# A change to a kernel

A Trainium2 kernel in raw Bass. Each change is traced through the code before it is run; then its result is given, and at the end why.

## The inputs

From the reference program:

~~~python
kernel_name = 'mk_xattn_seq_d2_seqx_r8_e5b3ff'
~~~

The reference program's inputs, by name, type and shape:

~~~text
x: float32 [8, 56, 256]
ctx_2048: float32 [8, 1500, 256]
mask_BxS2_bf1: bool [8, 1500]
L0_xattn_ln1_scale: float32 [256]
L0_xattn_ln1_offset: float32 [256]
L0_xattn_wq1: float32 [256, 2048]
L0_xattn_bq1: float32 [2048]
L0_xattn_wk1: float32 [256, 2048]
L0_xattn_bk1: float32 [2048]
L0_xattn_wv1: float32 [256, 2048]
L0_xattn_bv1: float32 [2048]
L0_xattn_wo1: float32 [2048, 256]
L0_xattn_bo1: float32 [256]
L0_xattn_bias_k1: float32 [1, 1, 16, 128]
L0_xattn_bias_v1: float32 [1, 1, 16, 128]
L0_xattn_ln2_scale: float32 [256]
L0_xattn_ln2_offset: float32 [256]
L0_xattn_wq2: float32 [256, 2048]
L0_xattn_bq2: float32 [2048]
L0_xattn_wk2: float32 [256, 2048]
L0_xattn_bk2: float32 [2048]
L0_xattn_wv2: float32 [256, 2048]
L0_xattn_bv2: float32 [2048]
L0_xattn_wo2: float32 [2048, 256]
L0_xattn_bo2: float32 [256]
L0_xattn_bias_k2: float32 [1, 1, 16, 128]
L0_xattn_bias_v2: float32 [1, 1, 16, 128]
L0_xattn_ln_mlp_scale: float32 [256]
L0_xattn_ln_mlp_offset: float32 [256]
L0_xattn_w_fc1: float32 [256, 1024]
L0_xattn_b_fc1: float32 [1024]
L0_xattn_w_fc2: float32 [1024, 256]
L0_xattn_b_fc2: float32 [256]
L1_xattn_Wq: float32 [256, 256]
L1_xattn_Wk: float32 [256, 256]
L1_xattn_Wv: float32 [256, 256]
L1_xattn_Wo: float32 [256, 256]
L1_xattn_ln_gamma: float32 [256]
L1_xattn_ln_beta: float32 [256]
L1_xattn_gate: float32 [1]
~~~

## The kernel

This version passes the check below. Parts that the changes do not touch are left out, as marked.

~~~python
from contextlib import ExitStack
import concourse.bass as bass
from concourse import mybir
ALU = mybir.AluOpType
ACT = mybir.ActivationFunctionType
F32 = mybir.dt.float32
F16 = mybir.dt.float16
BF16 = mybir.dt.bfloat16
U8 = mybir.dt.uint8
AX_X = mybir.AxisListType.X
B, Q, D, T, H, F = 8, 56, 256, 1500, 16, 1024
P = 128
DC = D // P
NQ = B * Q
R = H * Q
RT = R // P
# ... lines 17 to 19 left out
TILES = B * RT
QP = NQ // 4
NB = 3
CW = T // NB
TPB = NT // NB
# ... lines 25 to 52 left out
WINDOWS = [sorted({r // WR for r in (s * P, s * P + P - 1)}) for s in range(RT)]
# ... lines 54 to 71 left out
def build(nc, x_t, ctx_nat, ctx_t, ctx_p, mask, pack, vrows, gate, wq, wk, wv, wo, wkv2, wq2, wo2, w1, w2, scratch, out):
    es = ExitStack()
    with es:
        def sb(name, shape, dt=F32):
            return es.enter_context(nc.sbuf_tensor(name, shape, dt))
        def sem(name):
            return es.enter_context(nc.semaphore(name))
# ... lines 79 to 85 left out
        core = sb("core", [P, (VSLOTS + KSLOTS) * UNIT // 2 + probT_bytes // 4])
# ... lines 87 to 112 left out
        nmax = core[:, at:at + 2].rearrange("p (i n) -> p i n", i=2)
# ... lines 114 to 140 left out
        tokrow = rowbuf[:, 0:R].bitcast(F16).rearrange("p (i r) -> p i r", i=2)
# ... lines 142 to 148 left out
        one = sb("one", [P, 1], F16)
        epsc = sb("epsc", [P, 2])
        warm = sb("warm", [P, 1])
        mx3 = sb("mx3", [P, 2, 4])
# ... lines 153 to 176 left out
        SC = es.enter_context(nc.psum_tensor("SC", [P, 6 * 512], F32))
        S = [SC[:, i * 512:(i + 1) * 512] for i in range(NB)]
        TB = [SC[:, i * 512:(i + 1) * 512] for i in (3, 4)]
        M = SC[:, 5 * 512:6 * 512]
        PV = [es.enter_context(nc.psum_tensor(f"PV{i}", [P, 512], F32)) for i in range(2)]
        rs = S[0][:, 8:8 + NQ]
        VAR = [S[0], TB[0]]
# ... lines 184 to 233 left out
        h_ready = sem("h_ready")
        x_ready = sem("x_ready")
        q_mm = sem("q_mm")
        qp_mm = sem("qp_mm")
        qp_hi = sem("qp_hi")
        qp_lo = sem("qp_lo")
        tok_scores = sem("tok_scores")
        tok_ready = sem("tok_ready")
        tokrow_full = [sem(f"tokrow_full{k}") for k in range(2)]
        split_hi = sem("split_hi")
        m_mm = sem("m_mm")
        m_hi = sem("m_hi")
        m_lo = sem("m_lo")
        w_hi = sem("w_hi")
        w_lo = sem("w_lo")
        in_qo = sem("in_qo")
        aq_mm = sem("aq_mm")
        aq_hi = sem("aq_hi")
        aq_lo = sem("aq_lo")
        qbd_ready = sem("qbd_ready")
        mask_sum = sem("mask_sum")
# ... lines 255 to 260 stand in the diff
        pv_done = sem("pv_done")
        ph_hi = sem("ph_hi")
        ph_lo = sem("ph_lo")
        pth_full = [sem(f"pth_full{k}") for k in range(2)]
        ptl_full = [sem(f"ptl_full{k}") for k in range(2)]
        av_hi = sem("av_hi")
        av_lo = sem("av_lo")
        av_full = [sem(f"av_full{k}") for k in range(2)]
        rinv_ready = sem("rinv_ready")
        scale_ready = sem("scale_ready")
        ptok_done = sem("ptok_done")
        tok_turned = sem("tok_turned")
        tok_moved = sem("tok_moved")
        tok_out = sem("tok_out")
        tok_in = sem("tok_in")
        ptok_hi = sem("ptok_hi")
        ptok_pad = sem("ptok_pad")
        ptok_ready = sem("ptok_ready")
        tok_hi = sem("tok_hi")
        stats_done = sem("stats_done")
        ln_step = sem("ln_step")
        ln_step2 = sem("ln_step2")
# ... lines 283 to 294 left out
        q_lo = sem("q_lo")
# ... lines 296 to 307 left out
        W_Q, W_O = [], []
        for l in range(2):
# ... lines 310 to 313 left out
            W_O.append(len(chunks))
# ... lines 315 to 334 left out
        def slot_units(y):
            b, s = divmod(y, RT)
            return [NT * (b + 1) + j for j in SLOT_UNITS[s] if 0 <= y and NT * (b + 1) + j < NT * B]
        def at_slot(table, y):
            b, s = divmod(y, RT)
            if s not in table:
                return None
            back, w = table[s]
            return (b + back, w) if 0 <= b + back < B else None
        def unit_bank(n, y):
            if n < FIRST_MLP_UNIT:
                return (M, S[1], PV[0][:, :], PV[1][:, :])[n % 4]
            if n < PRE_UNITS:
                return (M, S[1])[n % 2]
            return (TB + [M])[n % NB]
        def unit_out(n, half):
            v, k = n % VSLOTS * UNIT, (VSLOTS + n % KSLOTS) * UNIT
            both = core16[:, v:v + 2 * (k - v)].rearrange("p (i n) -> p i n", i=2)[:, :, 0:UNIT]
            return both.rearrange("p i (h s d) -> p i h s d", h=H, s=2)[:, :, :, half, :]
        def unit_in(bank):
            return bank.rearrange("p (i h d) -> p i h d", i=2, h=H)
        def values(n, w):
            v = n % VSLOTS * UNIT
            return core16[:, v + w * P:v + (w + 1) * P]
        def scores_of(y):
            return SC[:, 0:T]
        def col(name, c):
            a = PACK[name] + c
            return pk[:, a:a + 1]
        SETS = ((S[0], S[1], S[2]), (TB[0], TB[1], M))
# ... lines 365 to 373 stand in the diff
        @block.sync
        def _(sp):
            def weights(lo, hi):
                for n in range(lo, hi):
                    if n >= 4:
                        sp.wait_ge(w_lo, 2 * (n - 3))
                    src = chunks[n][0]
                    sp.dma_start(wring[:, n % 4, 0:src.shape[1]], src).then_inc(w_full[n % 4], 16)
            def piece(l, b, k, natural):
                if l < 2:
                    n = 8 * (B * l + b) + (4 if natural else 0) + k
                    if n >= 4:
                        sp.wait_ge(stage_free, n - 3)
                    if B * l + b > B and not natural:
                        sp.wait_ge(stats_done, 4 * (b - 1) + k + 1)
                else:
                    sp.wait_ge(stage_free, 16 * B + 4 * b + k - 3)
                    if b == 0:
                        sp.wait_ge(stats_done, 4 * (B - 1) + k + 1)
                if natural:
                    src = ctx_nat[b, :, k * JP * D:(k + 1) * JP * D]
                    dst = stage[:, k, :]
                elif l == 2:
# ... lines 397 to 403 left out
            def token_row(l, b):
                g = B * l + b
                if g > 1:
                    sp.wait_ge(score_ready, 3 * RT * (g - 1))
                sp.wait_ge(tok_ready, l + 1)
                for n in range(4):
                    part, i = divmod(n, 2)
                    sp.dma_start(tokrow[n:n + 1, b % 2, :].rearrange("p (h q) -> p h q", h=H),
                                 tok_hl[part * H:(part + 1) * H, i, b * Q:(b + 1) * Q]).then_inc(tokrow_full[b % 2], 16)
            def mask_load(b):
                if b > 0:
                    sp.wait_ge(mask_ready, b)
                sp.dma_start(mask8[:, :], mask[b:b + 1, :].broadcast_to([P, T])).then_inc(mask_full, 16)
            def turn_high(t):
                i = t % 2
                sp.wait_ge(ph_hi, t + 1)
                if t >= 2:
                    sp.wait_ge(pv_done, t - 1)
                sp.dma_start_transpose(pT[:, i, 0:NT, :], ph[:, i, 0:TC]).then_inc(pth_full[i], 16)
            def turn_low(t):
                i = t % 2
                sp.wait_ge(ph_lo, t + 1)
                sp.dma_start_transpose(pT[:, i, NT:2 * NT, :], ph[:, i, TC:2 * TC]).then_inc(ptl_full[i], 16)
            def turn_average(t):
                g, s = divmod(t, RT)
                i = t % 2
                sp.wait_ge(av_lo, t + 1)
# ... lines 431 to 438 stand in the diff
                if s == 0 and 1 <= g and g + 1 < 2 * B + 1:
                    piece((g + 1) // B, (g + 1) % B, 3, False)
                if g == 2 * B - 1 and s == 3:
                    sp.wait_ge(pv_done, RT * g)
                    sp.dma_start(kvraw, wkv2.rearrange("p (c e) -> p c e", c=DC)).then_inc(in_kv, 16)
            def turn_keys(g):
                b, k = divmod(g, PIECES)
                sp.wait_ge(m_lo, 3 * g + 3)
                if b >= 2:
                    sp.wait_ge(as_score, RT * (b - 1))
                at = (VSLOTS + 3 * g % KSLOTS) * UNIT
                o = kst[:, b % 2, k * JP:(k + 1) * JP, :, :].rearrange("p j w t -> p (j w) t")
                sp.dma_start_transpose(o, core16[:, at:at + JP * UNIT]).then_inc(kt_full[g % 2], 16)
            def turn_audio(y):
                b, s = divmod(y, RT)
                i = y % 2
                sp.wait_ge(aph_hi, y + 1)
                if b > 0:
                    sp.wait_ge(apv_done, NW * (b - 1) + LAST_WINDOW[s] + 1)
                sp.dma_start_transpose(probT[:, 0:NT, s * P:(s + 1) * P], aph[:, i, 0:TC]).then_inc(apth_full[i], 16)
                sp.wait_ge(aph_lo, y + 1)
                sp.dma_start_transpose(probT[:, NT:2 * NT, s * P:(s + 1) * P], aph[:, i, TC:2 * TC])\
# ... lines 461 to 465 left out
                sp.wait_ge(tok_out, 16 * (l + 1))
                sp.wait_ge(ptok_pad, 1)
                for r in TOK_ROWS:
                    sp.dma_start(ptok[r:r + H, :].rearrange("p (b q) -> p b q", b=B),
                                 scratch.rearrange("(b h q) -> h b q", b=B, h=H)).then_inc(tok_in, 16)
            def attention(l):
                t0 = TILES * l
                token_row(l, 0)
                token_row(l, 1)
                for x in range(TILES + LAG + 1):
                    b, s = divmod(x, RT)
                    if 1 <= x <= TILES:
                        turn_high(t0 + x - 1)
                    if 1 <= x <= TILES:
                        turn_low(t0 + x - 1)
                    if x == TILES + LAG - 1:
                        token_probs_out(l)
                    if x == TILES + LAG:
                        token_probs_in(l)
                    if x > LAG:
                        turn_average(t0 + x - LAG - 1)
                    if x < TILES:
# ... lines 488 to 495 stand in the diff
            weights(0, 4)
            for k in range(PIECES):
                piece(0, 0, k, False)
            sp.dma_start(tg[:, 0:1], gate.broadcast_to([P, 1])).then_inc(in_gate, 16)
            weights(4, 8)
            for k in range(PIECES):
                piece(0, 0, k, True)
            for k in range(PIECES):
                piece(0, 1, k, False)
            attention(0)
            weights(W_O[0] + 4, W_O[0] + 8)
            weights(W_Q[1], W_Q[1] + 8)
            attention(1)
            piece(2, 1, 3, False)
            mask_load(0)
            sp.dma_start(wqa.rearrange("p c w e -> p (c w e)"), wq2).then_inc(in_qo, 16)
            sp.dma_start(woa.rearrange("p w e -> p (w e)"), wo2).then_inc(in_qo, 16)
            weights(W_O[1] + 4, len(chunks))
            for g in range(PIECES):
                turn_keys(g)
            for y in range(RT * B + 1):
                b, s = divmod(y, RT)
# ... lines 518 to 533 left out
        def _(pool):
# ... lines 535 to 540 left out
            nc.gpsimd.memset(one[:, :], 1.0)
# ... lines 542 to 580 left out
            def split(g, natural):
                l, b = divmod(g, B)
                par = g % 2
                if g >= 2:
                    if natural:
                        pool.wait_ge(pv_done, RT * (g - 1))
                    else:
                        pool.wait_ge(score_ready, 3 * RT * (g - 1))
                for k in range(PIECES):
# ... lines 590 to 592 left out
                    if natural:
                        src = stageN[:, k, :, :]
                        hi, lo = (nat[:, par, i, k * JP:(k + 1) * JP, :] for i in range(2))
                    else:
                        w = T * DC // PIECES
                        src = stageT[:, k, :]
                        hi, lo = (ctxT[:, par, i, k * w // T, (k * w) % T:(k * w) % T + w] for i in range(2))
# ... lines 600 to 609 left out
            def split_audio(b, k):
                if b == 0:
                    pool.wait_ge(score_ready, 3 * RT * (2 * B - 1))
# ... lines 613 to 615 left out
                if b >= 2:
                    between_tiles(RT * (b - 2) + 2 + k)
# ... lines 618 to 621 left out
            def spread_queries(b):
                if b >= 2:
                    pool.wait_ge(as_score, RT * (b - 1))
                rows = qbd[:, b % 2, :, :].rearrange("p s (w n) -> p s w n", w=NW)
                q = qhl[:, :, :, b * Q:(b + 1) * Q].rearrange("p w s q -> p s w q")
                for h in range(HW):
                    between_tiles(RT * (b - 1) + h // 2)
# ... lines 629 to 657 left out
        def _(pe):
            def mm(o, a, c, start, stop, skip=False):
                return nc.tensor.matmul(o, a, c, start=start, stop=stop, skip_group_check=skip)
            def layer_norm(n, fill):
                if n == 0:
                    pe.wait_ge(in_x, 16)
                for c in range(DC):
                    if n > 0:
                        pe.wait_ge(x_ready, DC * (n - 1) + c + 1)
                    ins = mm(S[2][:, 0:NQ], dmean[:, :], xT[:, c, :], c == 0, c == DC - 1)
# ... lines 668 to 671 left out
                for c in range(DC):
                    pe.wait_ge(sq_ready, DC * n + c + 1)
                    for j in range(NQ // QP):
                        ins = mm(VAR[c][0:QP, j:j + 1], sq[:, c, j * QP:(j + 1) * QP], dmean[:, 0:1], True, True)
# ... lines 676 to 680 left out
                for j in range(NQ // QP):
                    ins = mm(rs[:, j * QP:(j + 1) * QP], std[0:QP, 4 + j:5 + j].broadcast_to([QP, P]),
# ... lines 683 to 685 left out
            def keep_clock(count):
                for _ in range(count):
                    mm(TB[1][:, 0:P], dmean[:, :], dmean[:, :], True, True)
# ... lines 689 to 692 left out
            def mm3(o, a, c, start, stop):
                for n, (i, j) in enumerate(PASSES):
                    ins = mm(o, a(i), c(j), start and n == 0, stop and n == 2)
                return ins
            def first_product(o, n, chunk, width):
                for c in range(DC):
                    w = weights_in(chunk, c).rearrange("p s (c n) -> p s c n", c=DC)
                    pe.wait_ge(h_hi, DC * n + c + 1)
                    for i in range(2):
                        mm(o, w[:, i, c, 0:width], hT[:, 0, c, :], c == 0 and i == 0, False)
                for c in range(DC):
                    w = weights_in(chunk, c).rearrange("p s (c n) -> p s c n", c=DC)
                    pe.wait_ge(h_ready, DC * n + c + 1)
                    ins = mm(o, w[:, 0, c, 0:width], hT[:, 1, c, :], False, c == DC - 1)
                return ins
            def query_projection(l):
                def query(h):
                    if h == 0:
                        if l > 0:
                            pe.wait_ge(q_lo, H * l - 1)
                        first_product(TB[0][:, 0:NQ], l, W_Q[l], KD).then_inc(q_mm, 1)
                        return
                    if l > 0 or h >= 2:
                        pe.wait_ge(q_lo, H * l + h - 1)
                    j = h % HPC
                    for c in range(DC):
                        w = weights_in(W_Q[l] + h // HPC * 2, c).rearrange("p s (c n) -> p s c n", c=DC)
                        ins = mm3(TB[h % 2][:, 0:NQ], lambda i: w[:, i, c, j * KD:(j + 1) * KD],
                                  lambda i: hT[:, i, c, :], c == 0, c == DC - 1)
                    ins.then_inc(q_mm, 1)
                def through_keys(h):
                    w = weights_in(W_Q[l] + h // HPC * 2 + 1).rearrange("p s (j n) -> p s j n", j=HPC)
                    q = lambda i: hring[:, h % 4, i, :]
                    pe.wait_ge(q_lo, H * l + h + 1)
                    if h % 2 == 1 and h < H - 1:
                        token_score(h - 1)
# ... lines 729 to 735 stand in the diff
                def token_score(h):
                    if l == 0 and h == 0:
                        pe.wait_ge(const_ready, 4)
                    for i in range(2):
                        ins = mm(M[0:2 * H, 0:NQ], bkm[:, l, h, :, :].rearrange("p i g -> p (i g)"), hring[:, h % 4, i, :],
                                 h == 0 and i == 0, h == H - 1 and i == 1)
                    if h == H - 1:
                        ins.then_inc(tok_scores, 1)
                query(0)
                query(1)
# ... lines 746 to 766 stand in the diff
                    if x == 1 and c == 2:
                        pe.wait_ge(tok_ready, l + 1)
                    if t >= 2:
                        pe.wait_ge(exp_done, 3 * (t - 2) + c + 1)
                    bank = SETS[t % 2][c]
                    n = 0
                    for d in range(DC):
                        for qi, ci in PASSES:
# ... lines 775 to 790 stand in the diff
                if t >= 2:
                    pe.wait_ge(av_lo, t - 1)
                for j in range(NT):
                    w = width(j)
                    for ci in range(2):
                        mm(PV[i][:, 0:D], pT[0:w, i, j, :], nat[0:w, par, ci, j, :], j == 0 and ci == 0, False)
                pe.wait_ge(ptl_full[i], 16 * (t // 2 + 1))
                for j in range(NT):
                    w = width(j)
                    ins = mm(PV[i][:, 0:D], pT[0:w, i, NT + j, :], nat[0:w, par, 0, j, :], False, j == NT - 1)
                ins.then_inc(pv_done, 1)
            def attention(l):
                for x in range(1, TILES + LAG):
                    if x < TILES:
                        scores(l, x)
                    if x == TILES + LAG - 1:
                        head(l, 0)
                        pe.wait_ge(ptok_done, TILES * (l + 1))
                        nc.tensor.transpose(TB[0][0:TILES, 0:P], ptokc[:, :], ident[:, :]).then_inc(tok_turned, 1)
                        keep_clock(4)
                        for h in range(1, HEADS_IN_TAIL):
                            head(l, h)
                    if x >= LAG:
                        weigh(l, x - LAG)
            def unit(n, y):
                b, j = divmod(n, NT)
# ... lines 817 to 828 left out
                if n >= PRE_UNITS + NB:
                    pe.wait_ge(m_lo, n - 2)
                i = 0
                for d in range(DC):
                    for ai, wi in PASSES:
                        ins = mm(unit_bank(n, y), ctxA[:, ai, k, d, j % JP * P:(j % JP + 1) * P], wkv[:, wi, d, :],
# ... lines 835 to 837 left out
            def audio_scores(y):
                b, s = divmod(y, RT)
# ... lines 840 to 844 left out
                for c in range(NB):
# ... lines 846 to 851 left out
                    for w in WINDOWS[s]:
                        r0 = OFF[w] + s * P - BASE[w]
                        for i in range(2):
                            ins = mm(o, qbd[:, b % 2, i, r0:r0 + P], kst[:, b % 2, c * TPB:(c + 1) * TPB, w, :],
# ... lines 856 to 858 left out
            def audio_average(b, w):
                n = NW * b + w
                y = RT * b + FIRST_TILE[w]
# ... lines 862 to 865 left out
                for i in range(2):
                    for k in range(2):
                        pe.wait_ge((apth_full, aptl_full)[i][k], 16 * ((y + 2 - k) // 2))
                    for j in range(NT):
                        r = width(j)
                        ins = mm(PV[w % 2][:, 0:WR], values(NT * b + j, w)[0:r, :],
                                 probT[0:r, i * NT + j, w * WR:(w + 1) * WR], j == 0 and i == 0, j == NT - 1 and i == 1)
                ins.then_inc(apv_done, 1)
            def audio_attention():
                for y in range(RT * B + 3):
                    if y < RT * B:
# ... lines 877 to 883 left out
                    if y == RT * B:
                        for m in range(DC):
                            early_output(m)
            def early_output(m):
                pe.wait_ge(attn_ready, NW * (B - 1))
                for w in range(NW):
                    ins = mm(TB[m][:, 0:EARLY], woa[:, w, m * P:(m + 1) * P], attnT[:, w, 0:EARLY], w == 0, w == NW - 1)
                ins.then_inc(ew_mm, 1)
            def head(l, h):
                last = RT * (B - 1) + ((h + 1) * Q - 1) // P
# ... lines 894 to 901 left out
                for c in range(DC):
                    w = weights_in(W_O[l] + h // HPC * 2, c).rearrange("p s (c n) -> p s c n", c=DC)
                    mm3(o, lambda i: w[:, i, c, j * KD:(j + 1) * KD], lambda i: qs16[:, :, i, c, h * Q:(h + 1) * Q],
                        c == 0, False)
            def output_projection(l):
                def token_value(h):
# ... lines 908 to 910 left out
                    mm(head_bank(h)[:, 0:NQ], bvm[:, h, :], ptok16, False, True).then_inc(ah_mm, 1)
                def out(h):
                    w = weights_in(W_O[l] + h // HPC * 2 + 1).rearrange("p s (j n) -> p s j n", j=HPC)
# ... lines 914 to 916 left out
                    for c in range(DC):
                        ins = mm3(PV[c][:, 0:NQ], lambda i: w[:, i, h % HPC, c * P:(c + 1) * P],
# ... lines 919 to 925 left out
                for h in range(H):
# ... lines 927 to 931 left out
                    if l == 1 and h == 0:
# ... lines 933 to 935 left out
                        for c in range(DC):
                            ins = mm(TB[0], dmean[:, :], kvg[:, c, :], c == 0, c == DC - 1)
                        ins.then_inc(kv_mean, 1)
                    if l == 1 and h == H - 2:
                        pe.wait_ge(kv_centred, DC)
                        pe.wait_ge(wv2_ready, 1)
                        for w in range(NW):
                            for c in range(DC):
                                ins = mm(TB[0][:, w:w + 1], wv2[:, c, w * P:(w + 1) * P], col("beta", c), c == 0, c == DC - 1)
# ... lines 945 to 948 left out
            def mlp():
                def hidden(f):
# ... lines 951 to 954 left out
                    if f == 0:
                        first_product(TB[0][:, 0:NQ], 2, W_M, P).then_inc(f1_mm, 1)
                        return
                    for c in range(DC):
                        ins = mm3(TB[f % 2][:, 0:NQ], lambda i: w[:, i, c, j * P:(j + 1) * P],
                                  lambda i: hT[:, i, c, :], c == 0, c == DC - 1)
                    ins.then_inc(f1_mm, 1)
                def out(f):
# ... lines 963 to 966 left out
                    for c in range(DC):
                        ins = mm3(PV[c][:, 0:NQ], lambda i: w[:, i, f % 4, c * P:(c + 1) * P],
# ... lines 969 to 995 left out
            banks = PV + TB
            for w in range(NW):
                for c in range(DC):
                    pe.wait_ge(x_ready, 2 * DC + c + 1)
                    ins = mm(banks[w][:, 0:NQ], wqa[:, c, w, :], xT[:, c, :], c == 0, c == DC - 1)
                ins.then_inc(aq_mm, 1)
            audio_attention()
            pe.wait_ge(as_max, RT * B)
            for w in range(NW):
                pe.wait_ge(attn_ready, NW * (B - 1) + w + 1)
                for m in range(DC):
                    ins = mm((M, S[0])[m][:, 0:Q], woa[:, w, m * P:(m + 1) * P], attnT[:, w, EARLY:NQ], w == 0, w == NW - 1)
# ... lines 1008 to 1010 left out
        def _(act):
            def table(f):
                nc.scalar.activation(warm[:, :], epsc[:, 0:1], f)
            def layer_norm(n, fill=lambda at: None):
                if n == 0:
                    act.wait_ge(const_ready, 1)
                table(ACT.Sqrt)
# ... lines 1018 to 1026 left out
                    act.wait_ge(xn_ready, DC * n + c + 1)
                    nc.scalar.activation(hT[:, 0, c, :], xc[:, c, :], ACT.Identity,
                                         bias=col(f"ln_offset{n}", c)).then_inc(h_hi, 1)
                fill(2)
            def weights_high(i):
                n = i // 2
                act.wait_ge(w_full[n % 4], 16 * (n // 4 + 1))
                if n >= 4:
                    act.wait_ge(*chunks[n - 4][1])
                raw, hi, _ = split_of(i)
                nc.scalar.activation(hi, raw, ACT.Copy, scale=W_SCALE).then_inc(w_hi, 1)
            def query_projection(l):
                for h in range(H + 1):
                    if h < H:
                        act.wait_ge(q_mm, H * l + h + 1)
                        if h >= 4:
                            act.wait_ge(qp_mm, DC * (H * l + h - 3) + 1 - h % 2)
                        nc.scalar.activation(hring[:, h % 4, 0, :], TB[h % 2][:, 0:NQ], ACT.Identity,
                                             bias=col(("bq", l), h)).then_inc(q_hi, 1)
                    if h + 4 < 4 * WCH:
                        weights_high(2 * W_Q[l] + h + 4)
                    if h == H - 1:
# ... lines 1049 to 1054 stand in the diff
                            act.wait_ge(qp_mm, n + 1)
# ... lines 1056 to 1062 stand in the diff
                if c == 0:
                    act.wait_ge(negmax_ready, t + 1)
                    if t >= 2:
                        act.wait_ge(ptok_done, t - 1)
                nc.scalar.activation(prob[:, i, c * CW:c * CW + w], SETS[i][c][:, 0:w], ACT.Exp, bias=nmax[:, i, :],
                                     accum_out=sum3[:, i, c:c + 1]).then_inc(exp_done, 1)
            def probs_high(t):
                i = t % 2
                act.wait_ge(exp_done, 3 * t + 3)
                if t >= 2:
                    act.wait_ge(pth_full[i], 16 * (t // 2))
                nc.scalar.activation(ph[:, i, 0:T], prob[:, i, 0:T], ACT.Copy, scale=UP).then_inc(ph_hi, 1)
            def average_high(t):
                i = t % 2
                act.wait_ge(pv_done, t + 1)
                act.wait_ge(scale_ready, t + 1)
                if t >= 2:
                    act.wait_ge(av_full[i], 16 * (t // 2))
                nc.scalar.activation(av[:, i, 0:D], PV[i][:, 0:D], ACT.Copy, scale=rsc[:, t % 4, 1:2]).then_inc(av_hi, 1)
            def attention(l):
                for x in range(TILES + LAG + 1):
                    t = TILES * l + x
                    if x > LAG:
                        average_high(t - LAG - 1)
                    if x < TILES:
                        for c in range(NB):
                            exponentiate(l, t, c)
                        probs_high(t)
                    if x == TILES:
                        act.wait_ge(pth_full[0], 16 * (TILES // 2) * (l + 1))
                        act.wait_ge(ptl_full[0], 16 * (TILES // 2) * (l + 1))
                        for i in range(2):
                            weights_high(2 * W_O[l] + i)
                    if x == TILES + LAG - 1:
                        act.wait_ge(tok_turned, l + 1)
                        nc.scalar.activation(tokT, TB[0][0:TILES, 0:P], ACT.Copy).then_inc(tok_moved, 1)
                        table(ACT.Sqrt)
                        act.wait_ge(pth_full[1], 16 * (TILES // 2) * (l + 1))
                        act.wait_ge(ptl_full[1], 16 * (TILES // 2) * (l + 1))
                        for i in range(2, 6):
                            weights_high(2 * W_O[l] + i)
# ... lines 1104 to 1112 left out
            def audio_exponentiate(y):
                i = y % 2
                act.wait_ge(as_max, y + 1)
                nc.scalar.activation(prob[:, i, 0:T], prob[:, i, 0:T], ACT.Exp, scale=-1.0, bias=mx3[:, i, 0:1],
# ... lines 1117 to 1123 left out
            def pick_average(b, w):
                n = NW * b + w
                act.wait_ge(apv_done, n + 1)
                for h in range(HW):
                    own = slice(2 * KA * h, 2 * KA * (h + 1))
                    ins = nc.scalar.activation(attnT[own, w, b * Q:(b + 1) * Q], PV[w % 2][own, h * Q:(h + 1) * Q],
                                               ACT.Identity, scale=1.0 / PROB_SCALE, bias=vbias[own, w:w + 1])
                ins.then_inc(attn_ready, 1)
            def mask_row(b, par):
                act.wait_ge(mask_full, 16 * b + 16)
                nc.scalar.activation(maskb[:, par, :], mask8[:, :], ACT.Copy, accum_out=anym[:, 0:1])\
                    .then_inc(mask_sum, 1)
            def mask_addend(b, par):
                act.wait_ge(mask_term, 4 * b + 4)
                nc.scalar.activation(maskb[:, par, :], mask8[:, :], ACT.Identity, scale=-MASKED,
                                     bias=anym[:, 3:4]).then_inc(mask_ready, 1)
            def audio_attention():
                for y in range(RT * B + 4):
                    b, s = divmod(y, RT)
                    if 0 < y <= RT * B:
# ... lines 1144 to 1156 left out
            def output_projection(l):
                act.wait_ge(tok_in, 48 * (l + 1))
                nc.scalar.activation(ptok16, ptok, ACT.Copy, scale=TOK_SCALE).then_inc(ptok_hi, 1)
                for h in range(H):
# ... lines 1161 to 1173 left out
                    if l == 1 and h == H - 1:
                        act.wait_ge(vb_mm, 1)
                        nc.scalar.activation(vbias[:, :], TB[0][:, 0:NW], ACT.Copy, scale=0.5).then_inc(vb_ready, 1)
                    if h + 6 < 4 * WCH + 4:
                        weights_high(2 * W_O[l] + h + 6)
# ... lines 1179 to 1191 left out
            table(ACT.Gelu)
            for f in range(FC):
# ... lines 1194 to 1196 left out
                nc.scalar.activation(hid[:, f % 2, :], TB[f % 2][:, 0:NQ], ACT.Gelu, scale=1.0 / W_SCALE,
# ... lines 1198 to 1210 left out
            table(ACT.Exp)
            banks = PV + TB
# ... lines 1213 to 1217 left out
        def _(dve):
            def layer_norm(n, fill=lambda at: None):
                dve.wait_ge(mean_ready, n + 1)
                for c in range(DC):
                    ins = nc.vector.tensor_tensor(xc[:, c, :], xT[:, c, :], S[2][:, 0:NQ], ALU.subtract)
# ... lines 1223 to 1234 left out
                    nc.vector.scalar_tensor_tensor(xc[:, c, :], xc[:, c, :], col(f"ln_scale{n}", c), rs,
                                                   ALU.mult, ALU.mult).then_inc(xn_ready, 1)
                for c in range(DC):
                    dve.wait_ge(h_hi, DC * n + c + 1)
                    nc.vector.scalar_tensor_tensor(hT[:, 1, c, :], xc[:, c, :], col(f"ln_offset{n}", c),
                                                   hT[:, 0, c, :], ALU.add, ALU.subtract).then_inc(h_ready, 1)
                fill(2)
            def weights_low(i):
                dve.wait_ge(w_hi, i + 1)
                raw, hi, lo = split_of(i)
                nc.vector.scalar_tensor_tensor(lo, raw, W_SCALE, hi, ALU.mult, ALU.subtract).then_inc(w_lo, 1)
            def head_low(h, bank, ready, n, bias, done):
                dve.wait_ge(ready, n)
                nc.vector.scalar_tensor_tensor(hring[:, h % 4, 1, :], bank[:, 0:NQ], bias, hring[:, h % 4, 0, :],
                                               ALU.add, ALU.subtract).then_inc(done, 1)
            def query_projection(l):
                for h in range(H + 1):
                    if h < H:
                        head_low(h, TB[h % 2], q_hi, H * l + h + 1, col(("bq", l), h), q_lo)
                    if h + 4 < 4 * WCH:
                        weights_low(2 * W_Q[l] + h + 4)
                    if h == H - 1:
# ... lines 1257 to 1262 stand in the diff
                            dve.wait_ge(qp_hi, n + 1)
                            hi, lo = (qs16[:, :, i, c, (h - 1) * Q:h * Q] for i in range(2))
# ... lines 1265 to 1270 stand in the diff
                ins.then_inc(x_biased, 1)
            def average_low(t):
                i = t % 2
                dve.wait_ge(av_hi, t + 1)
                nc.vector.scalar_tensor_tensor(av[:, i, D:2 * D], PV[i][:, 0:D], rsc[:, t % 4, 1:2], av[:, i, 0:D],
                                               ALU.mult, ALU.subtract).then_inc(av_lo, 1)
            def ln_link(ins, n):
                ins.then_inc(ln_step, 1)
                dve.wait_ge(ln_step, n)
            def context_variance():
                dve.wait_ge(stats_done, 4 * B)
                st = stats[:, :, :, :].rearrange("p b j n -> p (b j) n")
                ln_link(nc.vector.tensor_tensor(stt[:, 1, :], st[:, :, 1], st[:, :, 4], ALU.subtract), 1)
                ln_link(nc.vector.tensor_tensor(stt[:, 0, :], st[:, :, 2], st[:, :, 5], ALU.add), 2)
                ln_link(nc.vector.scalar_tensor_tensor(stt[:, 1, :], stt[:, 1, :], D / 4.0, stt[:, 1, :],
                                                       ALU.mult, ALU.mult), 3)
                nc.vector.tensor_tensor(stt[:, 0, :], stt[:, 0, :], stt[:, 1, :], ALU.add).then_inc(ln_step2, 1)
                dve.wait_ge(ln_step2, 1)
                ln_link(nc.vector.tensor_scalar(stt[:, 0, :], stt[:, 0, :], 1.0 / D, None, ALU.mult), 4)
            def output_projection(l):
                dve.wait_ge(ptok_hi, l + 1)
                r = TOK_ROWS[2]
                nc.vector.scalar_tensor_tensor(ptok16[r:r + H, :], ptok[r:r + H, :], TOK_SCALE, ptok16[r:r + H, :],
                                               ALU.mult, ALU.subtract).then_inc(ptok_ready, 1)
                for h in range(H):
# ... lines 1296 to 1311 left out
                    if l == 1 and h in (2, 3):
                        c = h - 2
                        dve.wait_ge(kv_mean, 1)
                        nc.vector.tensor_tensor(kvg[:, c, :], kvg[:, c, :], TB[0], ALU.subtract).then_inc(kv_centred, 1)
# ... lines 1316 to 1320 left out
                    if h + 6 < 4 * WCH + 4:
                        weights_low(2 * W_O[l] + h + 6)
            def maximum(t, c):
                w = CW + 1 if c == NB - 1 else CW
                dve.wait_ge(score_ready, 3 * t + c + 1)
                nc.vector.tensor_reduce(mx3[:, t % 2, c:c + 1], SETS[t % 2][c][:, 0:w], AX_X, ALU.max)\
                    .then_inc(max_part, 1)
            def audio_minimum(y):
                b, i = y // RT, y % 2
                dve.wait_ge(as_score, y + 1)
                nc.vector.tensor_tensor_reduce(
                    out=prob[:, i, 0:T], in0=scores_of(y), in1=maskb[:, b % 2, :], scale=1.0, scalar=3.0e38,
                    op0=ALU.add, op1=ALU.min, accum_out=mx3[:, i, 0:1]).then_inc(as_max, 1)
# ... lines 1334 to 1346 left out
            def row_maximum(t):
                i = t % 2
                dve.wait_ge(max_part, 3 * t + 3)
                nc.vector.tensor_reduce(nmax[:, i, :], mx3[:, i, 0:NB], AX_X, ALU.max, negate=True)\
                    .then_inc(negmax_ready, 1)
            def total(t):
                dve.wait_ge(exp_done, 3 * t + 3)
                nc.vector.tensor_reduce(rsum[:, t % 2, 0:1], sum3[:, t % 2, 0:NB], AX_X, ALU.add).then_inc(sum_ready, 1)
# ... lines 1355 to 1374 left out
                    ins = nc.vector.scalar_tensor_tensor(lo[:, i, :, :], src[:, i, :, :], rstd[:, n:n + 1], hi[:, i, :, :],
                                                         ALU.mult, ALU.subtract)
                ins.then_inc(m_lo, 1)
            def context_stats(b, k):
                dve.wait_ge(stage_full[k], 16 * slot_uses(1, b, True))
                for j in range(JP):
                    ins = nc.vector.bn_stats(stats[:, b, k * JP + j, :], stageN[:, k, j, :])
                ins.then_inc(stats_done, 1)
            def mask_term_of(b):
                dve.wait_ge(mask_sum, b + 1)
                base = 4 * b
                nc.vector.tensor_scalar(anym[:, 1:2], anym[:, 0:1], 1.0, 1.0, ALU.min, ALU.subtract)\
                    .then_inc(mask_term, 1)
                dve.wait_ge(mask_term, base + 1)
                nc.vector.tensor_scalar(anym[:, 2:3], anym[:, 1:2], 3.0e38, 4.0, ALU.mult, ALU.mult)\
                    .then_inc(mask_term, 1)
                dve.wait_ge(mask_term, base + 2)
                nc.vector.tensor_scalar(anym[:, 1:2], anym[:, 2:3], 0.0, MASKED, ALU.mult, ALU.add)\
                    .then_inc(mask_term, 1)
                dve.wait_ge(mask_term, base + 3)
                nc.vector.tensor_copy(anym[:, 3:4], anym[:, 1:2]).then_inc(mask_term, 1)
            def attention(l):
# ... lines 1397 to 1403 stand in the diff
                        maximum(t, 2)
                        row_maximum(t)
                    if 1 <= x <= TILES:
                        total(t - 1)
                        probs_low(t - 1)
                        inverse(t - 1)
# ... lines 1410 to 1420 stand in the diff
                        bias_stream(f"bo{l}")
                    if x == LAG and l == 0:
                        r = TOK_ROWS[1]
                        dve.wait_ge(bd_step, 3)
                        nc.vector.tensor_tensor(bvd16[r:r + H, :, :], bvd[r:r + H, :, :], bvd16[r:r + H, :, :],
                                                ALU.subtract).then_inc(bvd_ready, 1)
                    if x > LAG:
                        average_low(t - LAG - 1)
                    if x < TILES and s >= 3 and B - 1 <= g < 2 * B - 1:
                        context_stats(g - B + 1, s - 3)
                    if x == TILES + LAG - 1:
                        for i in range(2, 6):
                            weights_low(2 * W_O[l] + i)
            def add_output(l):
                dve.wait_ge(x_biased, l + 1)
                for c in range(DC):
                    if c == 0:
                        dve.wait_ge(wo_half, l + 1)
                    else:
                        dve.wait_ge(wo_mm, H * (l + 1))
                    nc.vector.scalar_tensor_tensor(xT[:, c, :], PV[c][:, 0:NQ], W_SCALE ** -2, xT[:, c, :],
                                                   ALU.mult, ALU.add).then_inc(x_ready, 1)
# ... lines 1443 to 1448 left out
            def audio_attention():
                for y in range(RT * B + 1):
                    b, s = divmod(y, RT)
# ... lines 1452 to 1455 left out
                    if 0 < y <= RT * B:
                        audio_low(y - 1)
                    if y == RT * B:
                        add_audio(TB, ew_mm, 0, EARLY)
# ... lines 1460 to 1515 left out
            for c in range(DC):
# ... lines 1517 to 1520 left out
                nc.vector.scalar_tensor_tensor(xT[:, c, :], PV[c][:, 0:NQ], 1.0 / W_SCALE, xT[:, c, :],
                                               ALU.mult, ALU.add).then_inc(x_ready, 1)
            banks = PV + TB
# ... lines 1524 to 1533 left out
            add_audio((M, S[0]), aw_mm, EARLY, NQ)
# ... lines 1535 to 1592 left out
    args.update(wkv2=args.pop("aw_kv"), wq2=args.pop("aw_q"), wo2=args.pop("aw_o"))
# ... lines 1594 to 1597 left out
~~~

## The check

Each version is built for the chip and then run in the instruction-level simulator with its race detector on. The run must end, and the outputs must be finite and agree with the reference within bounds. A version can fail by a data race, a semaphore race, a deadlock, NaN or inf, wrong values, a read of memory that it has not written, or a refusal by the build. The simulator fills memory that was never written with NaN and refuses most reads of bytes that still belong to an earlier tile. The race detector takes semaphore waits and drains, with what follows from them, as order. Queue order serves between TensorE's matmuls and transposes, except in the row-tile case below; on another engine it does not order a compute instruction's write after an earlier compute instruction's read, whatever the distance. It also counts as data races, when nothing orders them, two engines on one PSUM bank and 32-partition quadrant, reads included; two matmuls from different row tiles of one tiling mode into one bank and quadrant; and two Pool instructions in which different Q7 cores both read or both write the same 16 partitions, the cores being counted from each operand's start partition. A wait on an engine's compute instruction covers its earlier compute instructions. Most reads of SBUF or PSUM bytes last written under another tensor's name are refused, padding included.

## Change 1, to the kernel above

~~~diff
--- before.py
+++ after.py
@@ -255,6 +255,8 @@
         mask_term = sem("mask_term")
         score_ready = sem("score_ready")
         max_part = sem("max_part")
+        early_scores = sem("early_scores")
+        token_max = sem("token_max")
         negmax_ready = sem("negmax_ready")
         exp_done = sem("exp_done")
         sum_ready = sem("sum_ready")
@@ -365,9 +367,7 @@
         def head_bank(h):
             return (S[0], S[1], S[2], TB[1], M)[h % (HEADS_AHEAD + 1)]
         def key_bank(h, c):
-            if h == H - 2:
-                return TB[c]
-            return PV[c] if h % 2 else S[c]
+            return PV[c] if h % 2 or h == H - 2 else S[c]
         def width(c):
             return LAST if c == NT - 1 else P
         block = es.enter_context(nc.Block())
@@ -431,8 +431,9 @@
                 o = qs16[:, g % B, :, :, s * P:(s + 1) * P].rearrange("p s c r -> p (s c) r")
                 sp.dma_start_transpose(o, av[:, i, :]).then_inc(av_full[i], 16)
             def loads(g, s):
-                if s in (1, 2) and g + 1 < 2 * B:
-                    for k in (2 * s - 2, 2 * s - 1):
+                first = 2 if g % B == 0 else 1
+                if s in (first, first + 1) and g + 1 < 2 * B:
+                    for k in (2 * (s - first), 2 * (s - first) + 1):
                         piece((g + 1) // B, (g + 1) % B, k, True)
                 if s >= 4 and g + 2 < 2 * B + 2:
                     piece((g + 2) // B, (g + 2) % B, s - 4, False)
@@ -488,8 +489,8 @@
                         loads(B * l + b, s)
                         if s == 0 and 1 <= b < B - 1:
                             token_row(l, b + 1)
-                        if x < 4:
-                            weights(W_O[l] + x, W_O[l] + x + 1)
+                        if 2 <= x < 6:
+                            weights(W_O[l] + x - 2, W_O[l] + x - 1)
             sp.dma_start(xT[:, :, :], x_t).then_inc(in_x, 16)
             sp.dma_start(pk[:, :], pack).then_inc(in_pack, 16)
             sp.dma_start(vr[:, :, :, :], vrows).then_inc(in_pack, 16)
@@ -729,7 +730,9 @@
                         token_score(h)
                     for c in range(DC):
                         n = DC * (H * l + h) + c
-                        if n >= 4:
+                        if h >= H - 2:
+                            pe.wait_ge(qp_lo, n - 1)
+                        elif n >= 4:
                             pe.wait_ge(qp_lo, n - 3)
                         ins = mm3(key_bank(h, c)[:, 0:NQ], lambda i: w[:, i, h % HPC, c * P:(c + 1) * P], q, True, True)
                         ins.then_inc(qp_mm, 1)
@@ -746,21 +749,23 @@
                 for h in range(H):
                     if h + 2 < H:
                         query(h + 2)
-                    if h >= H - 2:
-                        pe.wait_ge(qp_lo, DC * (H * l + H - 4) + h - (H - 2) + 1)
-                        scores(l, 0, h - (H - 2))
-                    if h == H - 2:
-                        pe.wait_ge(q_lo, H * (l + 1))
-                        token_score(h)
-                        token_score(h + 1)
-                    through_keys(h)
+                    if h < H - 2:
+                        through_keys(h)
+                pe.wait_ge(qp_lo, DC * (H * l + 3))
                 scores(l, 0, NB - 1)
+                pe.wait_ge(q_lo, H * (l + 1))
+                token_score(H - 2)
+                token_score(H - 1)
+                through_keys(H - 2)
+                for c in range(NB - 1):
+                    pe.wait_ge(qp_lo, DC * (H * l + H - 4) + c + 1)
+                    scores(l, 0, c)
+                through_keys(H - 1)
+                token_column(l, 0)
             def scores(l, x, only=None):
                 b, s = divmod(x, RT)
                 g, t = B * l + b, TILES * l + x
                 par = b % 2
-                if x == 1:
-                    pe.wait_ge(qp_lo, DC * H * (l + 1))
                 if s == 0:
                     pe.wait_ge(stage_free, 8 * g + 4)
                 for c in range(NB) if only is None else (only,):
@@ -775,16 +780,29 @@
                             ins = mm(bank[:, 0:CW], qs16[:, b, qi, d, s * P:(s + 1) * P],
                                      ctxT[:, par, ci, d, c * CW:(c + 1) * CW], n == 0, n == 3 * DC - 1)
                             n += 1
-                    if c == NB - 1:
-                        if s == 0:
-                            pe.wait_ge(tokrow_full[par], 256 * l + 32 * (b - par) + 64)
-                        ins = mm(bank[:, CW:CW + 1], tokrow[:, par, s * P:(s + 1) * P], one[:, :],
-                                 False, True, skip=True)
-                    ins.then_inc(score_ready, 1)
+                    if c < NB - 1:
+                        ins.then_inc(score_ready, 1)
+                    elif x == 0:
+                        ins.then_inc(early_scores, 1)
+                    else:
+                        token_column(l, x)
+            def token_column(l, x):
+                b, s = divmod(x, RT)
+                par = b % 2
+                bank = SETS[(TILES * l + x) % 2][NB - 1]
+                if x == 0:
+                    pe.wait_ge(max_part, 3 * TILES * l + 1)
+                if s == 0:
+                    pe.wait_ge(tokrow_full[par], 256 * l + 32 * (b - par) + 64)
+                ins = mm(bank[:, CW:CW + 1], tokrow[:, par, s * P:(s + 1) * P], one[:, :],
+                         False, True, skip=True)
+                ins.then_inc(score_ready, 1)
             def weigh(l, x):
                 b, s = divmod(x, RT)
                 g, t = B * l + b, TILES * l + x
                 i, par = t % 2, b % 2
+                if x == 0:
+                    pe.wait_ge(qp_lo, DC * H * (l + 1))
                 if s == 0:
                     pe.wait_ge(stage_free, 8 * g + 8)
                 pe.wait_ge(pth_full[i], 16 * (t // 2 + 1))
@@ -1049,6 +1067,8 @@
                         act.wait_ge(tok_scores, l + 1)
                         nc.scalar.activation(tok_hl[:, 0, :], M[0:2 * H, 0:NQ], ACT.Copy, scale=QK_SCALE)\
                             .then_inc(tok_hi, 1)
+                    if h == H:
+                        table(ACT.Exp)
                     if h > 0:
                         for c in range(DC):
                             n = DC * (H * l + h - 1) + c
@@ -1056,7 +1076,6 @@
                             o = qs16[:, :, 0, c, (h - 1) * Q:h * Q]
                             nc.scalar.activation(o, key_bank(h - 1, c)[:, 0:NQ].rearrange("p (b q) -> p b q", b=B),
                                                  ACT.Copy, scale=QK_SCALE).then_inc(qp_hi, 1)
-                table(ACT.Exp)
             def exponentiate(l, t, c):
                 i = t % 2
                 w = CW + 1 if c == NB - 1 else CW
@@ -1257,6 +1276,8 @@
                         dve.wait_ge(tok_hi, l + 1)
                         nc.vector.scalar_tensor_tensor(tok_hl[:, 1, :], M[0:2 * H, 0:NQ], QK_SCALE, tok_hl[:, 0, :],
                                                        ALU.mult, ALU.subtract).then_inc(tok_ready, 1)
+                    if h == H:
+                        first_maximum(l)
                     if h > 0:
                         for c in range(DC):
                             n = DC * (H * l + h - 1) + c
@@ -1265,6 +1286,19 @@
                             nc.vector.scalar_tensor_tensor(
                                 lo, key_bank(h - 1, c)[:, 0:NQ].rearrange("p (b q) -> p b q", b=B), QK_SCALE, hi,
                                 ALU.mult, ALU.subtract).then_inc(qp_lo, 1)
+            def first_maximum(l):
+                t = TILES * l
+                dve.wait_ge(early_scores, l + 1)
+                nc.vector.tensor_reduce(mx3[:, 0, NB - 1:NB], SETS[0][NB - 1][:, 0:CW], AX_X, ALU.max).then_inc(max_part, 1)
+                for c in range(NB - 1):
+                    dve.wait_ge(score_ready, 3 * t + c + 1)
+                    nc.vector.tensor_reduce(mx3[:, 0, c:c + 1], SETS[0][c][:, 0:CW], AX_X, ALU.max).then_inc(max_part, 1)
+                dve.wait_ge(score_ready, 3 * t + NB)
+                nc.vector.tensor_copy(mx3[:, 0, NB:NB + 1], SETS[0][NB - 1][:, CW:CW + 1]).then_inc(token_max, 1)
+                dve.wait_ge(max_part, 3 * t + NB)
+                dve.wait_ge(token_max, l + 1)
+                nc.vector.tensor_reduce(nmax[:, 0, :], mx3[:, 0, 0:NB + 1], AX_X, ALU.max, negate=True)\
+                    .then_inc(negmax_ready, 1)
             def bias_stream(name):
                 for c in range(DC):
                     ins = nc.vector.tensor_scalar(xT[:, c, :], xT[:, c, :], col(name, c), None, ALU.add)
@@ -1397,7 +1431,7 @@
                 for x in range(TILES + LAG + 1):
                     b, s = divmod(x, RT)
                     g, t = B * l + b, TILES * l + x
-                    if x < TILES:
+                    if 0 < x < TILES:
                         maximum(t, 0)
                     if x in (1, TILES - 1):
                         maximum(t, 1)
@@ -1410,11 +1444,11 @@
                     if x == TILES:
                         for i in range(2):
                             weights_low(2 * W_O[l] + i)
-                    if x < TILES and x not in (1, TILES - 1):
+                    if 0 < x < TILES and x not in (1, TILES - 1):
                         maximum(t, 1)
                     if 1 <= x <= TILES:
                         scales(t - 1)
-                    if x < TILES and x not in (1, TILES - 1):
+                    if 0 < x < TILES and x not in (1, TILES - 1):
                         maximum(t, 2)
                         row_maximum(t)
                     if x == LAG + 1:
~~~

### Trace

1. The hunks in order.
   - Two semaphores are added, `early_scores` and `token_max`.
   - `key_bank(14, c)` moves from `TB[c]` to `PV[c]`.
   - `loads` shifts the natural pieces to s=2,3 when g%8==0.
   - The `W_O` weight loads move from x=0..3 to x=2..5.
   - `through_keys` waits `qp_lo >= n-1` for heads 14 and 15.
   - The tail of the PE projection is reordered, with tile 0's bank 2 scored first. The `x == 1` wait on `qp_lo` leaves `scores`.
   - The token column becomes `token_column`, with a `max_part` wait at x=0. `weigh(l,0)` gains the `qp_lo` wait.
   - ACT's `table(ACT.Exp)` moves before head 15's copies.
   - DVE gains `first_maximum(l)` before head 15's `qp_lo`, and tile 0 leaves the `attention` maxima.

2. Numbers used below: H=16, DC=2, RT=7, TILES=56, Q=56, CW=500. `SETS[0]` is S0,S1,S2 and `SETS[1]` is TB0,TB1,M. `qp_lo` is 32l+2h+c+1 once head h, half c is done.

3. Does head 14 in PV overwrite head 13 before it is read? Head 13 has n=26,27 and counts 27,28. Head 14 has n=28,29 and waits 27,28. Head 15 has n=30,31 and waits 29,30, which are head 14's halves. DVE's `qp_lo` follows its wait on `qp_hi`, so ACT's read is covered too. Head 13 itself waits 23,24, which is head 11. For l=1 every value carries +32. Each half is released exactly before its reuse.

4. Is the early `scores(l,0,2)` fed? It reads qs16 rows 0..127 of b=0, which are heads 0, 1 and part of 2. `pe.wait_ge(qp_lo, DC * (H * l + 3))` is 32l+6, so heads 0..2 are complete. Its target S[2] was last read by the layer norm's subtract, which precedes `h_ready`, and `first_product` waits on that. At l=1, t=56 also waits exp_done 3·54+3. The `stage_free` wait is 4 or 68, which the old code also needed before head 14. Pool's split g=8 needs score_ready 147.

5. S[0] and S[1] for tile 0: head 12 was the last key product there. `qp_lo >= 2(16l+12)+c+1` gives 25 and 26, which are head 12's halves. Closed.

6. The wait removed from x=1 guarded three things.
   - TB[0] and TB[1]: their last occupants are now queries 14 and 15. `pe.wait_ge(q_lo, H * (l + 1))` stands before `token_score(H - 2)` and covers both readers through q_hi. M still has `tok_ready` at x=1, c=2.
   - PV: `weigh(l,0)` now waits 32(l+1) before its first PV write.
   - qs16 rows: x=1 reads heads 2..4 and x=4 heads 9..11, and both are under the 25/26 waits. x=5 reads heads 11..13, and 28 was already waited. x=6 reads heads 13..15, and LAG's value is not printed. Could x=6 run ahead of head 15? `scores` for x=6 waits exp_done 3·4+1 (plus the layer's base). That exp follows `negmax_ready` 5, from a DVE `row_maximum` issued after head 15's `qp_lo`. A wait on an engine's compute instruction covers its earlier compute instructions, so the order holds for any LAG.

7. Token column and S[2]. PE's last bank-2 score matmul increments `early_scores`. DVE reduces `SETS[0][2][:, 0:CW]` and increments max_part to 168l+1, and PE waits exactly that before writing column 500. Prior layers give 3 per tile, 56·3=168. No bank overlap results. Is accumulation right? The Trainium skill's PSUM page says the first matmul's flag clears the bank's bits and a later unflagged one overwrites where the bit is clear. Columns 0..499 were set and column 500 stays clear, and no start matmul enters S[2] in between. The column is overwritten with the token score, as intended.

8. Do the three engines deadlock here? PE: through_keys(13), scores c=2, wait q_lo 16. DVE reaches q_lo 16 after head 13's qp_lo, already possible because qp_mm 28 was issued. ACT then gets tok_scores, DVE tok_ready, SP `token_row(l,0)`. PE's through_keys(14) needs only 27,28. DVE iteration 15 yields qp_lo 29,30 before `first_maximum`, so through_keys(15) runs. Then DVE at h=16 waits early_scores (given), score_ready 3t+1, 3t+2 (given before through_keys(15)), and 3t+3 from `token_column`. The latter needs max_part, given first, and tokrow_full 256l+64. SP's `token_row(1,0)` needs score_ready 147 and `token_row(1,1)` needs 168, both from layer 0. No cycle.

9. score_ready in tile 0 is c=0, then c=1, then the column: three increments. `if c < NB - 1` and the `x == 0` branch keep the count, so Pool's and SP's 3·RT multiples stay true. `early_scores` does not feed them.

10. `first_maximum` writes. mx3 is [P,2,4], so index 3 is in bounds, written by `tensor_copy` and read after `token_max`. The reduces are read after max_part 3t+3. WAR at l=1: old mx3[:,0] and nmax[:,0] readers belong to t=54. early_scores follows exp_done 165, which follows both. At t=2, `maximum(2,0)` waits score_ready 7, behind exp_done 1, behind `negmax_ready` 1. The maximum covers 0..499 in each bank plus column 500, matching the old CW+1 width. A PSUM source into fp32 SBUF is legal for DVE.

11. Does ACT touch a bank DVE is reading? exp on S0..S2 follows negmax_ready, after all of DVE's reads there. Head 15: DVE reads PV[c] only after qp_hi for c, while ACT is on the other bank or S. The Exp table before Copy: cheap functions such as copy appear in every set, per the Trainium skill's ScalarE page, so the values hold.

12. `loads`. g=0: naturals k0,k1 at s=2 and k2,k3 at s=3, before the next transposed pieces at s=4. Order per slot is unchanged. The stage_free waits 9..12 are met by Pool's T pieces. g=8: `context_stats(1,0)` at DVE x=3 needs SP's x=2 load, which needs ph_lo of tile 1 from DVE x=2. k2 and k3 load at x=3, for s=5,6. g=9 onward keeps s=1,2. No stall that closes a ring.

13. `weights` at x=2..5: indices x-2 = 0..3, four chunks as before. The waits are w_lo 2(n-3), up to 2·W_O[l], met in the projection at h≤11 (WCH is unprinted). They are first used at x==TILES.

14. Nested names `token_column` and `first_maximum` are defined before the calls execute. Two more semaphores are added; the total cannot be formed from the printed lines, but the growth is small.

15. Nothing open is found. The riskiest new access is the token column written into S[2] while DVE evaluates tile 0; `pe.wait_ge(max_part, 3 * TILES * l + 1)` closes it. Next is the dropped x=1 wait, closed by q_lo 16(l+1), by weigh's qp_lo and by the exp_done chain. Hidden lines leave a small residue of doubt. The forecast is that the version passes.

Verdict before the run: it passes the check (chance of passing: 89 in 100).

### Result

The version passed the check. It also gave the right result on a Trainium2 chip.

## Why change 1 passed

A near version failed with a data race:

~~~text
PsumBankConflict: PSUM bank conflict (core 0): PE WRITE(SC) and the earlier DVE READ(SC) both use PSUM bank 2, partitions 0-31, and nothing orders them: the earlier instruction is DVE instruction #73 and engine PE is only synchronized with DVE instructions through #72.
Prior Instruction I-16254 : DVE TensorReduce wait:S[early_scores]>=1 out=[dt.float32@mx3_set+2:[[8, 128], [1, 1]]] in=[dt.float32@SC_set+1024:[[3072, 128], [1, 500]]] op=AluOpType.max axis=AxisListType.X  update:S[max_part]++1
[cut]
~~~

From that version to this one:

~~~diff
--- before.py
+++ after.py
@@ -791,4 +791,6 @@
                 par = b % 2
                 bank = SETS[(TILES * l + x) % 2][NB - 1]
+                if x == 0:
+                    pe.wait_ge(max_part, 3 * TILES * l + 1)
                 if s == 0:
                     pe.wait_ge(tokrow_full[par], 256 * l + 32 * (b - par) + 64)
~~~

The new order puts the token column's matmul into column 500 of S[2] after DVE may have started reading columns 0 to 499 of that bank. In `first_maximum`, `early_scores` releases the reduce of `SETS[0][NB - 1][:, 0:CW]`, which increments `max_part` to 168l+1. PE then writes in `token_column`. The columns are disjoint, but the bank and quadrants are the same, and the skill's PSUM page and the check both forbid two engines there at once.

`pe.wait_ge(max_part, 3 * TILES * l + 1)` asks for 1 at l=0 and 169 at l=1, exactly that reduce's increment. DVE's next reads are in S[0] and S[1], and its copy of column 500 waits for `score_ready` 3t+3, which the column's matmul gives. The bank therefore passes from PE to DVE to PE and back.

The near version lacks only this wait. Its message names the `TensorReduce` on `SC_set+1024` with 500 columns, which is S[2], bank 2, waiting on `early_scores` and raising `max_part`. It also names a PE write with nothing to order it. The code makes that write the token column, since the other PE work between the bank 2 scores and the column goes to M, PV, S[0] and S[1]. No chip run of the near version is shown (not run).

The trace in hindsight. The forecast was right. Step 7 decided it: it names bank 2, the reduce, 56·3=168 and the wait on 168l+1, and also shows that column 500 is overwritten because its written-bit is still clear. Steps 3, 5 and 6 recount correctly: 27/28 and 29/30 for heads 14 and 15, 25/26 for head 12, and heads 13 to 15 for x=6, held by the `exp_done` chain. Step 13 rests on the unprinted WCH for "h≤11", and step 12 on Pool's partly left-out split; the pass settles both for the check. Step 14's semaphore total could not be formed; the build accepted it. The chip run gave the right result as well.

To carry over. When a matmul is split off so that another engine reads its PSUM bank between the two parts, check that the later write is ordered after that read, as by a wait for the read's own increment or for that of a later compute instruction of the reading engine, even where the columns are disjoint, and that no start matmul enters the bank in between.
